# A change to a kernel

A Trainium2 kernel in Tile. Each change is traced through the code before it is run; then its result is given, and at the end why.

## The inputs

The reference program's inputs, by name, type and shape:

~~~text
x: float32 [8, 96, 64, 64]
L0_conv_ln1_w: float32 [96]
L0_conv_ln1_b: float32 [96]
L0_conv_in_proj_w: float32 [384, 96]
L0_conv_conv_w: float32 [192, 1, 3, 3]
L0_conv_conv_b: float32 [192]
L0_conv_x_proj_w: float32 [4, 38, 192]
L0_conv_dt_projs_w: float32 [4, 192, 6]
L0_conv_dt_projs_b: float32 [4, 192]
L0_conv_A_logs: float32 [4, 192, 16]
L0_conv_Ds: float32 [4, 192]
L0_conv_out_norm_w: float32 [192]
L0_conv_out_norm_b: float32 [192]
L0_conv_out_proj_w: float32 [96, 192]
L0_conv_skip_scale: float32 [96]
L0_conv_skip_scale2: float32 [96]
L0_conv_ln2_w: float32 [96]
L0_conv_ln2_b: float32 [96]
L0_conv_cab1_w: float32 [32, 96, 3, 3]
L0_conv_cab1_b: float32 [32]
L0_conv_cab2_w: float32 [96, 32, 3, 3]
L0_conv_cab2_b: float32 [96]
L0_conv_ca1_w: float32 [3, 96]
L0_conv_ca1_b: float32 [3]
L0_conv_ca2_w: float32 [96, 3]
L0_conv_ca2_b: float32 [96]
L1_attn_Wqkv: float32 [96, 288]
L1_attn_bqkv: float32 [288]
L1_attn_Wff: float32 [96, 96]
L1_attn_bff: float32 [96]
L1_ffn_W1: float32 [384, 96]
L1_ffn_b1: float32 [384]
L1_ffn_W2: float32 [96, 384]
L1_ffn_b2: float32 [96]
~~~

## The kernel

This version passes the check below. Parts that the changes do not touch are left out, as marked.

~~~python
from contextlib import ExitStack
from itertools import chain
import concourse.bass as bass
import concourse.tile as tile
from concourse import mybir
from concourse.masks import make_identity
from concourse._compat import with_exitstack
F32 = mybir.dt.float32
F16 = mybir.dt.float16
F8 = mybir.dt.float8e5
AF = mybir.ActivationFunctionType
ALU = mybir.AluOpType
AX = mybir.AxisListType
PSUM = bass.MemoryType.PSUM
DRAM = bass.MemoryType.DRAM
ENG = mybir.EngineType
B, C, HW = 8, 96, 64
L = HW * HW
DI, N, R = 192, 16, 6
T = 512
NC = L // T
G = 4
XD = 2 * (R + 2 * N)
HID = 384
W2 = HW + 2
WORK = 14
HB = 6
RATE = 1.125
LAG = (None, None)
@with_exitstack
def kernel_body(ctx: ExitStack, tc: tile.TileContext, a, out):
    nc = tc.nc
    P = 128
    ctx.enter_context(tc.manual_schedule(engines={ENG.PE, ENG.Activation, ENG.DVE, ENG.Pool, ENG.SP}))
    wp = ctx.enter_context(tc.tile_pool(name="weights", bufs=1))
    dram = ctx.enter_context(tc.tile_pool(name="scratch", bufs=2, space=DRAM))
    psum = ctx.enter_context(tc.tile_pool(name="psum", bufs=1, space=PSUM))
    BANKS = {"da": 3, "dt": 1, "f": 2, "y01": 1, "y2": 1}
    def bank(tag, name):
        return psum.tile([P, T], F32, tag=tag, name=name, bufs=BANKS[tag])
    ident = wp.tile([P, P], F32, name="ident")
    make_identity(nc, ident)
    def const(shape, value, name):
        t = wp.tile(shape, F32, name=name)
        nc.vector.memset(t, value)
        return t
# ... lines 47 to 49 left out
    def centering(n, m, diagonal, name):
        t = wp.tile([n, n if diagonal else P], F32, name=name)
        if diagonal:
            nc.vector.tensor_scalar(t, ident[:n, :n], 1.0 / m, None, ALU.subtract)
        else:
            nc.vector.memset(t, -1.0 / m)
        return t
# ... lines 57 to 60 left out
    halves = wp.tile([P, 64], F32, name="halves")
# ... lines 62 to 64 left out
    for base, mult, step in ((0, 1, -16), (15, -1, 16)):
        nc.gpsimd.affine_select(
            out=heads, in_=heads, compare_op=ALU.is_ge, fill=0.0, base=base,
            pattern=[[step, 6], [0, 16]], channel_multiplier=mult,
        )
    def into(t, src):
        nc.sync.dma_start(t, src)
        return t
    def load(name, shape):
        return into(wp.tile(shape, F32, name="w_" + name), a[name])
    xp_a = wp.tile([P, 2, XD], F32, name="xp_a")
    xp_b = wp.tile([P, 2, XD], F32, name="xp_b")
    cb_a = wp.tile([P, 1], F32, name="cb_a")
    cb_b = wp.tile([P, 1], F32, name="cb_b")
# ... lines 79 to 84 left out
    dt_w = wp.tile([P, 3, P], F32, name="dt_w")
# ... lines 86 to 91 left out
    wb = (load("wout01", [P, C]), wp.tile([P, C], F32, name="wout2"))
    wy = (wp.tile([P, C], F32, name="wy_a"), wp.tile([64, C], F32, name="wy_b"))
    skip2 = load("skip_scale2", [C, 1])
    cab1_b = wp.tile([P, 1], F32, name="cab1_b")
    for q in range(4):
        into(cab1_b[32 * q : 32 * q + 32], a["cab1_b"])
    cab2_w = wp.tile([C, 3, C], F32, name="cab2_w")
# ... lines 99 to 107 left out
    taps = wp.tile([C + 1, 9, DI], F32, name="taps")
    wz = wp.tile([C + 1, DI], F32, name="wz")
    cab1_w = wp.tile([C + 1, 9, 32], F32, name="cab1_w")
    dskip = wp.tile([C, C], F32, name="dskip")
    dd_a, dd_b = wp.tile([P, P], F32, name="dd_a"), wp.tile([64, 64], F32, name="dd_b")
    q8 = {}
    with tc.tile_pool(name="raw", bufs=1) as rp:
        def raw(name, shape):
            return into(rp.tile(shape, F32, name="raw_" + name), a[name])
        def quantized(name, shape, pool):
            q8[name] = pool.tile(shape, F8, name="q8_" + name)
            nc.vector.tensor_copy(q8[name], raw(name, shape), saturate=False)
            return q8[name]
        def widened(name, shape):
            t = wp.tile(shape, F32, name=name)
            nc.vector.tensor_copy(t, quantized(name, shape, rp))
            return t
# ... lines 125 to 127 left out
        def affine(w, b, srcs):
            m = rp.tile([C, C + 1], F32, name=w + "_m")
            nc.vector.tensor_scalar(m[:, 0:C], ident[:C, :C], raw(w, [C, 1]), None, ALU.mult)
            nc.vector.tensor_copy(m[:, C : C + 1], raw(b, [C, 1]))
            for dst, src in srcs:
                ps = bank("f", "fold")[: C + 1, : src.shape[1]]
                nc.tensor.matmul(ps, m, src, start=True, stop=True)
                nc.vector.tensor_copy(dst, ps)
        win_x = raw("win_x", [C, 3, P])
        wx0 = rp.tile([C, DI], F32, name="wx0")
        nc.vector.tensor_copy(wx0.rearrange("c (j d) -> c j d", j=3), win_x[:, :, 0:64])
        wx = rp.tile([C + 1, DI], F32, name="wx")
# ... lines 140 to 142 left out
        cwd = dram.tile([9, DI], F32, name="cwd", bufs=1)
        for j in range(3):
            into(cwd[:, 64 * j : 64 * j + 64], a["conv_w"][0:64, j, :].rearrange("p k -> k p"))
        cw = into(rp.tile([C + 1, 9, DI], F32, name="cw"), cwd.unsqueeze(0).to_broadcast([C + 1, 9, DI]))
        nc.vector.tensor_tensor(taps, cw, wx.unsqueeze(1).to_broadcast([C + 1, 9, DI]), ALU.mult)
        nc.vector.tensor_scalar(dskip, ident[:C, :C], raw("skip_scale", [C, 1]), None, ALU.mult)
        for name, dst, n in (("ds01", dd_a, P), ("ds2", dd_b, 64)):
            total = rp.tile([n, 1], F32, name="sum_" + name)
# ... lines 151 to 156 left out
        on_b2 = rp.tile([P, 1], F32, name="on_b2")
        for h in range(2):
            into(on_b2[64 * h : 64 * h + 64], a["on_b2"])
        nc.vector.tensor_scalar(wb[0], wb[0], raw("on_b01", [P, 1]), None, ALU.mult)
        nc.vector.tensor_scalar(wb[1], wb[1], on_b2, None, ALU.mult)
    pad = [wp.tile([C + 1, 8, W2], F32, name=f"pad{i}") for i in range(2)]
    for t in pad:
        nc.gpsimd.memset(t, 0.0)
        nc.gpsimd.memset(t[C : C + 1, :, 1 : HW + 1], 1.0)
    gm = wp.tile([P, 8, W2], F32, name="gm")
    nc.gpsimd.memset(gm, 0.0)
    dts = [wp.tile([P, T], F32, name=f"dts{i}") for i in range(2)]
    for t in dts:
        nc.vector.memset(t, 1.0)
    xnd = dram.tile([C + 1, W2, W2], F32, name="xnd", bufs=1)
    xld = dram.tile([C + 1, W2, W2], F32, name="xld", bufs=1)
    mid = dram.tile([32, W2, W2], F32, name="mid", bufs=1)
# ... lines 174 to 176 left out
    gram = wp.tile([C + 1, C + 1], F32, name="gram")
    totals = wp.tile([C, NC], F32, name="totals")
    sp = ctx.enter_context(tc.tile_pool(name="scan", bufs=2))
    fp = ctx.enter_context(tc.tile_pool(name="side", bufs=1))
    def work(name, p=P):
        return fp.tile([P, T], F32, tag="w", name=name, bufs=WORK)[:p]
    def windowed(ap):
        return ap.rearrange("p (w i j) -> p i w j", w=8, i=8)
    def raster(ap):
        return ap.rearrange("p (i w j) -> p i w j", i=8, w=8)
    def square(ap):
        return ap.rearrange("p (r w) -> p r w", r=8)
    def columns(ap, c):
        return ap.rearrange("p (h w i j) -> p w h j i", h=8, w=8, i=8)[:, c]
    def scanned(ap):
        return ap.rearrange("p (h j i) -> p h j i", h=8, j=8)
    def transposed(ap):
        return ap.rearrange("p (w i j) -> p w j i", w=8, i=8)
    def to_columns(t, c):
        return t.rearrange("d (w h e) -> d h w e", w=8, h=8)[:, c]
    def by_window(ap):
        return ap.rearrange("p (w e) -> p w e", w=8)
    def inner(im, r0):
        return im[:, r0 + 1 : r0 + 9, 1 : HW + 1]
    def rows2(img, r):
        return into(fp.tile([C + 1, 18, W2], F32, tag="im", name="im", bufs=2), img[:, r : r + 18, :])
    def inv_std(v, sign=1.0):
        r = work("rstd", C)
        nc.scalar.activation(r, v, AF.Ln, bias=eps[:C, :], scale=sign)
        nc.scalar.activation(r, r, AF.Exp, scale=-0.5)
        return r
    def norm(src):
        d = bank("f", "ctr")[:C, :]
        nc.tensor.matmul(d, cen_c, src, start=True, stop=True)
        yield from LAG
        sq = work("sq", C)
        nc.scalar.activation(sq, d, AF.Square)
        yield
        v = bank("f", "var")[:C, :]
        nc.tensor.matmul(v, ones_c, sq, start=True, stop=True)
        yield from LAG
        r = inv_std(v)
        yield from LAG
        return d, r
    def table(name):
        nc.scalar.preload_act_table_set(name)
    def front(b, s):
        s["zd"] = dram.tile([DI, L], F32, tag="zd", name="zd")
        s["base"] = dram.tile([C, L], F32, tag="base", name="base")
        s["u"] = [dram.tile([DI, L], F32, tag=f"u{p}", name=f"u{p}") for p in range(2)]
        s["y"] = [dram.tile([DI, L], F32, tag=f"y{p}", name=f"y{p}") for p in range(2)]
        s["xd"] = [dram.tile([XD, L], F32, tag=f"xd{p}", name=f"xd{p}") for p in range(2)]
        def xload(c):
            return into(work("x", C), a["x"][b, :, bass.ts(c, T)])
        x = xload(0)
        yield from LAG
        for c in range(NC):
            ahead = xload(c + 1) if c + 1 < NC else None
            d, r = yield from norm(x)
            xn = pad[c % 2]
            nc.vector.tensor_tensor(xn[0:C, :, 1 : HW + 1], square(d), square(r), ALU.mult)
            yield
            nc.sync.dma_start(xnd[:, 1 + 8 * c : 9 + 8 * c, :], xn)
            x = ahead
        yield
        def conv(jobs, lo, n):
            for k0 in range(0, 9, 3):
                for k in range(k0, k0 + 3):
                    dy, dx = divmod(k, 3)
                    for ps, im, r0 in jobs:
                        nc.tensor.matmul(
                            ps, taps[:, k, lo : lo + n], im[:, r0 + dy : r0 + dy + 8, dx : dx + HW],
                            start=k == 0, stop=k == 8,
                        )
                yield
        def silu(pre):
            table("silu_and_others")
            nc.scalar.activation(pre, pre, AF.Silu)
            table("natural_log_exp_and_others")
        def spill(dst, cs, pre):
            for q in range(2):
                nc.sync.dma_start(dst[0:P, cs[q]], pre[:, q, :])
                nc.sync.dma_start(dst[P:DI, cs[q]], pre[64 * q : 64 * q + 64, 2, :])
        for c0 in range(0, NC, 2):
            cs = (bass.ts(c0, T), bass.ts(c0 + 1, T))
            half = (slice(0, 64), slice(64, P))
            im = rows2(xnd, 8 * c0)
            x = [xload(c0), xload(c0 + 1)]
            pre = fp.tile([P, 3, T], F32, tag="pre", name="prez")
            yield from LAG
            for q in range(2):
                ps = bank("f", "z")
                nc.tensor.matmul(ps, wz[:, 0:P], inner(im, 8 * q), start=True, stop=True)
                yield from LAG
                nc.scalar.copy(pre[:, q, :], ps)
            ps = bank("f", "z")
            for q in range(2):
                nc.tensor.matmul(ps[half[q], :], wz[:, P:DI], inner(im, 8 * q), start=True, stop=True)
            yield from LAG
            nc.scalar.copy(pre[:, 2, :], ps)
            silu(pre)
            yield from LAG
            spill(s["zd"], cs, pre)
            for q in range(2):
                ps = bank("f", "base")[:C, :]
                nc.tensor.matmul(ps, dskip, x[q], start=True, stop=False)
                nc.tensor.matmul(ps, wb[0], pre[:, q, :], start=False, stop=False)
                nc.tensor.matmul(ps, wb[1][half[q], :], pre[half[q], 2, :], start=False, stop=True)
                yield from LAG
                ev = work("ev", C)
                nc.scalar.copy(ev, ps)
                yield
                nc.sync.dma_start(s["base"][:, cs[q]], ev)
            pre = fp.tile([P, 3, T], F32, tag="pre", name="preu")
            for q in range(2):
                ps = bank("f", "conv")
                yield from conv([(ps, im, 8 * q)], 0, P)
                yield
                nc.scalar.activation(windowed(pre[:, q, :]), raster(ps), AF.Identity, bias=cb_a)
            ps = bank("f", "conv")
            yield from conv([(ps[half[q], :], im, 8 * q) for q in range(2)], P, 64)
# ... lines 298 to 302 left out
            for i in range(3):
                col = work("col")
                nc.scalar.copy(scanned(col), transposed(pre[:, i, :]))
                yield from LAG
                for q, d in ((i, slice(0, P)),) if i < 2 else ((0, slice(P, DI)), (1, slice(P, DI))):
                    src = col if i < 2 else col[half[q]]
                    nc.sync.dma_start(to_columns(s["u"][1][d], c0 + q), by_window(src))
            for q in range(2):
                for p in range(2):
                    ps = bank("f", "xdbl")[:XD, :]
                    nc.tensor.matmul(ps, xp_a[:, p, :], pre[:, q, :], start=True, stop=False)
                    nc.tensor.matmul(ps, xp_b[half[q], p, :], pre[half[q], 2, :], start=False, stop=True)
                    yield from LAG
                    ev = work("ev", XD)
                    if p:
                        nc.scalar.copy(scanned(ev), transposed(ps))
                        yield
                        nc.sync.dma_start(to_columns(s["xd"][1], c0 + q), by_window(ev))
                    else:
                        nc.scalar.copy(ev, ps)
                        yield
                        nc.sync.dma_start(s["xd"][0][:, cs[q]], ev)
        yield
    def back_end(b, s):
        x1d = dram.tile([C, L], F32, tag="x1d", name="x1d", bufs=1)
        td = dram.tile([C, L], F32, tag="td", name="td", bufs=1)
        lnd = dram.tile([C + 1, L], F32, tag="lnd", name="lnd", bufs=1)
        def fetch(c):
            cs = bass.ts(c, T)
            return (
                into(work("ya"), s["y"][0][0:P, cs]), into(work("yb", 64), s["y"][0][P:DI, cs]),
                into(work("za"), s["zd"][0:P, cs]), into(work("zb", 64), s["zd"][P:DI, cs]),
                into(work("bs", C), s["base"][:, cs]),
            )
        def gated(c, got, ahead):
            ya, yb, za, zb, base = got
            sq, yz = (work("sqa"), work("sqb", 64)), (work("yza"), work("yzb", 64))
            for i, (n, w, z) in enumerate(((P, (cen_aa, cen_x[0:64, 0:P]), za), (64, (cen_x[:, 0:64], cen_bb), zb))):
                ps = bank("f", "dy")[:n, :]
                nc.tensor.matmul(ps, w[0], ya, start=True, stop=False)
                nc.tensor.matmul(ps, w[1], yb, start=False, stop=True)
                yield from LAG
                nc.scalar.activation(raster(sq[i]), windowed(ps), AF.Square)
                nc.vector.tensor_tensor(raster(yz[i]), windowed(ps), raster(z), ALU.mult)
                yield
            v = bank("f", "var")[:C, :]
            for i, n in enumerate((P, 64)):
                nc.tensor.matmul(v, cen_x[:n, 0:C], sq[i], start=i == 0, stop=i == 1)
            yield from LAG
            r = inv_std(v, -1.0)
            yield
            ps = bank("f", "attn")[:C, :]
            for i in range(2):
                nc.tensor.matmul(ps, wy[i], yz[i], start=i == 0, stop=i == 1)
            ahead.append(fetch(c + 1) if c + 1 < NC else None)
            yield from LAG
            x1 = work("x1", C)
            nc.vector.tensor_tensor(x1, ps, r, ALU.mult)
            nc.vector.tensor_tensor(x1, x1, base, ALU.add)
            yield
            nc.sync.dma_start(x1d[:, bass.ts(c, T)], x1)
            d, r = yield from norm(x1)
            xl = pad[c % 2]
            nc.vector.tensor_tensor(xl[0:C, :, 1 : HW + 1], square(d), square(r), ALU.mult)
            yield
            nc.sync.dma_start(xld[:, 1 + 8 * c : 9 + 8 * c, :], xl)
        def first_conv(h):
            im = [rows2(xld, 32 * h + 16 * i) for i in range(2)]
            yield from LAG + LAG
            ps = bank("f", "cab1")
            for k in range(9):
                dy, dx = divmod(k, 3)
                for q in range(4):
                    nc.tensor.matmul(
                        ps[32 * q : 32 * q + 32, :], cab1_w[:, k, :],
                        im[q // 2][:, 8 * (q % 2) + dy : 8 * (q % 2) + dy + 8, dx : dx + HW],
                        start=k == 0, stop=k == 8, tile_position=(0, 32 * q),
                    )
                yield
            yield
            table("gelu_and_others")
            nc.scalar.activation(gm[:, :, 1 : HW + 1], square(ps), AF.Gelu, bias=cab1_b)
            table("natural_log_exp_and_others")
            yield from LAG
            for q in range(4):
                r = 32 * h + 8 * q + 1
                nc.sync.dma_start(mid[:, r : r + 8, :], gm[32 * q : 32 * q + 32])
            yield
        for _ in range(14):
            yield
        got = fetch(0)
        yield from LAG
        for c in range(NC):
            ahead = []
            yield from gated(c, got, ahead)
            got = ahead[0]
            if c == 4:
                yield from first_conv(0)
        yield from first_conv(1)
        def shifted(c):
            full = fp.tile([C, 8, W2], F32, tag="m3", name="m3", bufs=2)
            for dy in range(3):
                into(full[32 * dy : 32 * dy + 32], mid[:, 8 * c + dy : 8 * c + dy + 8, :])
            return full
        m3 = shifted(0)
        yield from LAG + LAG
        for c in range(NC):
            ahead = shifted(c + 1) if c + 1 < NC else None
            ps = bank("f", "cab2")[:C, :]
            for dx in range(3):
                nc.tensor.matmul(ps, cab2_w[:, dx, :], m3[:, :, dx : dx + HW], start=dx == 0, stop=dx == 2)
            yield from LAG
            t = work("t", C)
            nc.scalar.activation(t, ps, AF.Identity, bias=cab2_b)
            yield
            nc.vector.tensor_reduce(totals[:, c : c + 1], t, AX.X, ALU.add)
            nc.sync.dma_start(td[:, bass.ts(c, T)], t)
            m3 = ahead
        def tx(c):
            cs = bass.ts(c, T)
            return into(work("t", C), td[:, cs]), into(work("x1", C), x1d[:, cs])
        ahead = tx(0)
        mean = fp.tile([C, 1], F32, tag="mean", name="mean")
        nc.vector.tensor_reduce(mean, totals, AX.X, ALU.add)
        nc.vector.tensor_scalar(mean, mean, 1.0 / L, None, ALU.mult)
        ps = bank("f", "ca1")[:3, 0:1]
        nc.tensor.matmul(ps, ca1_w, mean, start=True, stop=True)
        yield from LAG
        hid = fp.tile([3, 1], F32, tag="hid", name="hid")
        nc.scalar.activation(hid, ps, AF.Relu, bias=ca1_b)
        yield
        ps = bank("f", "ca2")[:C, 0:1]
        nc.tensor.matmul(ps, ca2_w, hid, start=True, stop=True)
        yield from LAG
        gate = fp.tile([C, 1], F32, tag="gate", name="gate")
        nc.scalar.activation(gate, ps, AF.Exp, bias=ca2_b, scale=-1.0)
# ... lines 439 to 442 left out
        for c in range(NC):
            t, x1 = ahead
            ahead = tx(c + 1) if c + 1 < NC else None
            nc.scalar.activation(x1, x1, AF.Copy, scale=skip2)
            yield
            nc.vector.scalar_tensor_tensor(t, t, gate, x1, ALU.mult, ALU.add)
            yield
            nc.sync.dma_start(x1d[:, bass.ts(c, T)], t)
            d, r = yield from norm(t)
            ln = work("ln", C + 1)
            nc.gpsimd.memset(ln[C : C + 1, :], 1.0)
            nc.vector.tensor_tensor(ln[0:C, :], d, r, ALU.mult)
            yield
            nc.sync.dma_start(lnd[:, bass.ts(c, T)], ln)
            ps = bank("f", "lnt")
            for i in range(4):
                nc.tensor.transpose(
                    ps[:, i * (C + 1) : (i + 1) * (C + 1)], ln[:, bass.ts(i, P)], ident[: C + 1, : C + 1]
                )
            yield from LAG
# ... lines 463 to 470 left out
            if c == 0:
                nc.vector.tensor_copy(gram, ps)
            else:
                nc.vector.tensor_tensor(gram, ps, gram, ALU.add)
        def lt(c):
            cs = bass.ts(c, T)
            return into(work("ln", C + 1), lnd[:, cs]), into(work("t", C), x1d[:, cs])
        ahead = lt(0)
        last = gram
        for w, lhs, n, name in (
            (wkv[:, 0:C], gram, C + 1, "gk"), (None, wkv[:, C : 2 * C], C, "vk"),
            (wff, None, C, "kvf"), (None, wq, C + 1, "qkvf"),
        ):
            ps = bank("f", name)[:n, :C]
            nc.tensor.matmul(ps, last if lhs is None else lhs, last if w is None else w, start=True, stop=True)
            yield from LAG
            last = fp.tile([n, C], F32, tag=name, name=name)
# ... lines 488 to 492 left out
        for c in range(NC):
# ... lines 494 to 501 left out
            x8 = fp.tile([C, T], F8, tag="x8", name="x8")
            nc.vector.tensor_tensor(x8, d, r, ALU.mult, saturate=False)
            yield
            h16 = fp.tile([P, 3, T], F16, tag="h16", name="h16")
            h8 = fp.tile([P, 3, T], F8, tag="h8", name="h8")
            for f in range(3):
                ps = bank("f", "ff1")
                nc.tensor.matmul(ps, w1[:, bass.ts(f, P)], x8, start=True, stop=True)
                yield from LAG
                nc.scalar.copy(h16[:, f, :], ps)
                nc.scalar.activation(h16[:, f, :], h16[:, f, :], AF.Relu, bias=b1[:, f : f + 1])
            yield
            nc.scalar.activation(h8, h16, AF.Copy, saturate=False)
            yield
            ps = bank("f", "ff2")[:C, :]
            for f in range(3):
                nc.tensor.matmul(ps, w2[:, f, :], h8[:, f, :], start=f == 0, stop=f == 2)
            yield from LAG
            o16 = fp.tile([C, T], F16, tag="o16", name="o16")
            nc.scalar.copy(o16, ps)
            nc.scalar.activation(o16, o16, AF.Identity, bias=b2)
            yield
            nc.gpsimd.tensor_tensor(t, t, o16, ALU.add)
            yield from LAG
            nc.sync.dma_start(out[b, :, bass.ts(c, T)], t)
        yield
    def states(u, what, g):
        t = sp.tile([P, G, T], F32, tag="bc"[what], name="bc"[what])
        r0 = u.back * (XD // 2) + what * N + g * 2 * G
        src = u.s["xd"][u.pair][r0 : r0 + 2 * G, bass.ts(u.c, T)].rearrange("(m h) l -> h m l", h=2)
        for h in range(2):
            nc.sync.dma_start(t[64 * h : 64 * h + 64], src[h].unsqueeze(0).to_broadcast([64, G, T]))
        u.bc[what, g] = t
    def fetched(u):
        cs = bass.ts(u.c, T)
        r0 = u.back * (XD // 2) + 2 * N
        u.dts = dts[u.i % 2][32 * u.k : 32 * u.k + R + 1]
        nc.sync.dma_start(u.dts[0:R, :], u.s["xd"][u.pair][r0 : r0 + R, cs])
        u.du = sp.tile([P, 3, T], F32, tag="du", name="du")
        u.delta = sp.tile([P, 3, T], F32, tag="delta", name="delta")
        for h in range(2):
            nc.sync.dma_start(
                u.du[64 * h : 64 * h + 64], u.s["u"][u.pair][:, cs].rearrange("(j d) l -> d j l", j=3)
            )
    def steps(u, j):
        ps = bank("dt", "dt")
        nc.tensor.matmul(ps, dt_w[32 * u.k : 32 * u.k + R + 1, j, :], u.dts, start=True, stop=True)
        yield from LAG
        e = sp.tile([P, T], F32, tag="e", name="e")
        nc.scalar.activation(e, ps, AF.Abs)
        nc.scalar.activation(e, e, AF.Exp, scale=-1.0)
        yield
        nc.scalar.activation(e, e, AF.Ln, bias=one)
        yield from LAG
        nc.vector.scalar_tensor_tensor(u.delta[:, j, :], ps, 0.0, e, ALU.max, ALU.add)
        nc.gpsimd.tensor_tensor(u.du[:, j, :], u.delta[:, j, :], u.du[:, j, :], ALU.mult)
    def ahead_of(u):
        fetched(u)
        yield from LAG + LAG
        for j in range(3):
            yield from steps(u, j)
    class Unit:
        pass
    units = []
    for b in range(out.shape[0]):
        s = {"b": b}
        for pair in (1, 0):
# ... lines 569 to 575 left out
    TILES = [(g, j) for g in range(2) for j in range(3)]
    def inputs(u, n):
        g, j = TILES[n]
        hb = u.hb[n] = sp.tile([P, G, T], F32, tag="hb", name="hb", bufs=HB)
        nc.gpsimd.tensor_tensor(hb, u.bc[0, g], u.du[:, j, :].unsqueeze(1).to_broadcast([P, G, T]), ALU.mult)
    def before(u):
        src = u.s["u"][1] if u.k == 1 else u.s["y"][u.pair]
        cs = bass.ts(u.c, T)
        u.plain = [
            into(sp.tile([n, T], F32, tag=f"u{n}", name=f"u{n}", bufs=1), src[lo : lo + n, cs])
            for lo, n in ((0, P), (P, 64))
        ]
    def sums(u, ns):
        if ns[0] == 0:
            u.p = (bank("y01", "p01"), bank("y2", "p2"))
        at = (u.p[0][0:64, :], u.p[0][64:128, :], u.p[1][0:64, :])
        for m in range(G):
            for n in ns:
                g, j = TILES[n]
                nc.tensor.matmul(
                    at[j], halves, u.hb[n][:, m, :], start=g == 0 and m == 0, stop=False, skip_group_check=True
                )
        if ns[-1] == 5:
            mine = (dd_a, dd_b) if u.k == 1 else (ident, ident[0:64, 0:64])
            for ps, w, x in zip((u.p[0], u.p[1][0:64, :]), mine, u.plain):
                nc.tensor.matmul(ps, w, x, start=False, stop=True, skip_group_check=True)
    def gather(u):
        yt = []
        for ps, n in ((u.p[0], P), (u.p[1][0:64, :], 64)):
            t = work("yt", n)
            if u.k == 3:
                nc.scalar.copy(transposed(t), scanned(ps))
            else:
                nc.scalar.copy(t, ps)
            yt.append(t)
        return yt
    def put(u, yt):
        dst = u.s["y"][1 if u.k == 1 else 0]
        for t, d in zip(yt, (slice(0, P), slice(P, DI))):
            if u.k == 3:
                nc.sync.dma_start(to_columns(dst[d], u.c), by_window(t))
            else:
                nc.sync.dma_start(dst[d, bass.ts(u.c, T)], t)
    def drained(*steps):
        for g in steps:
            for _ in g:
                pass
    table("natural_log_exp_and_others")
    drained(front(0, units[0].s))
    drained(ahead_of(units[0]))
    for what in range(2):
        for g in range(2):
            states(units[0], what, g)
    inputs(units[0], 0)
    inputs(units[0], 1)
    side, coming, carry, credit = iter(()), iter(()), None, 0.0
    old = None
    kept = []
    for u in units:
        last = units[u.i - 1] if u.i else None
        after = units[u.i + 1] if u.i + 1 < len(units) else None
        if u.new:
            drained(side)
            b = u.s["b"]
            side = chain(
                back_end(b - 1, last.s) if b else (), front(b + 1, units[u.i + 32].s) if after and b + 1 < out.shape[0] else ()
            )
        if after:
            if after.new:
                drained(side)
            coming = ahead_of(after)
        if u.start:
            carry = sp.tile([P, 24], F32, tag="carry", name="carry")
        for n, (g, j) in enumerate(TILES):
            hb, at = u.hb[n], 0 if u.back else T - 1
            banked = n % 2 == 0
            for m in range(G):
# ... lines 653 to 662 left out
                if banked:
                    nc.vector.tensor_tensor(hb[:, m, :], da, u.bc[1, g][:, m, :], ALU.mult)
                    kept.append(lambda col=col, da=da, at=at: nc.scalar.copy(col, da[:, at : at + 1]))
                else:
                    kept.append(lambda: None)
                if m == 1:
                    if old:
                        old()
                        old = None
                    if n + 2 < 6:
                        inputs(u, n + 2)
                    elif after:
                        inputs(after, n - 4)
                if m == 2:
                    if n == 3:
                        sums(u, (0, 1))
                    elif n == 4:
                        sums(u, (2,))
                    elif n == 0 and last:
                        sums(last, (3, 4))
                    elif n == 1 and last:
                        sums(last, (5,))
                if m == 3:
                    if n == 1:
                        if last:
                            states(u, 1, 1)
                        if after:
                            states(after, 0, 0)
                    elif n == 2:
                        if last:
                            put(last, last.yt)
                    elif n == 3:
                        before(u)
                    elif n == 4 and after:
                        states(after, 0, 1)
                        states(after, 1, 0)
                if m == 0 and n == 2 and last:
                    last.yt = gather(last)
                next(coming, None)
                credit += RATE
                while credit >= 1:
                    credit -= 1
                    next(side, None)
            if not banked:
                def old(u=u, g=g, j=j, hb=hb, carry=carry, at=at):
                    nc.scalar.copy(
                        carry[:, 8 * j + g * G : 8 * j + g * G + G].unsqueeze(2), hb[:, :, at : at + 1]
                    )
                    nc.gpsimd.tensor_tensor(hb, hb, u.bc[1, g], ALU.mult)
        drained(coming)
    old()
    sums(u, (3, 4))
    sums(u, (5,))
    put(u, gather(u))
    drained(side)
    drained(back_end(out.shape[0] - 1, u.s))
def _layouts(i):
    import numpy as np
    def conv(name):
        return np.asarray(i["L0_conv_" + name])
    def twice(v):
        v = v.reshape(v.shape[:-1] + (3, 1, 64))
        return np.broadcast_to(v, v.shape[:-2] + (2, 64)).reshape(v.shape[:-3] + (3, 128))
    w_in = conv("in_proj_w")
    xp = conv("x_proj_w")
    xp = np.concatenate([xp[:, R:], xp[:, :R]], axis=1)
    xp = np.stack([np.concatenate([xp[p], xp[p + 2]], axis=0) for p in range(2)])
    al = conv("A_logs").reshape(4, 3, 64, 8, 2)
    ds = conv("Ds").T
    wqkv, bqkv = np.asarray(i["L1_attn_Wqkv"]), np.asarray(i["L1_attn_bqkv"])
    aug = np.concatenate([wqkv, bqkv[None]], axis=0)
    col = lambda v: np.asarray(v).reshape(-1, 1)
    return {
        "x": np.asarray(i["x"]).reshape(B, C, L),
        "ln1_w": col(conv("ln1_w")), "ln1_b": col(conv("ln1_b")),
        "win_x": twice(w_in[:DI].T), "win_z": w_in[DI:].T,
        "conv_w": twice(conv("conv_w").reshape(DI, 9).T).transpose(2, 1, 0),
        "conv_b": twice(conv("conv_b")).T,
        "x_proj": xp.reshape(2, XD, 3, 64).transpose(3, 0, 2, 1),
        "dt_w": twice(conv("dt_projs_w").transpose(2, 0, 1)),
        "dt_b": twice(conv("dt_projs_b")).transpose(2, 0, 1),
        "a_logs": al.transpose(4, 2, 0, 1, 3).reshape(128, 4, 3, 8),
        "ds01": ds[:128], "ds2": ds[128:],
        "on_w01": col(conv("out_norm_w")[:128]), "on_w2": col(conv("out_norm_w")[128:]),
        "on_b01": col(conv("out_norm_b")[:128]), "on_b2": col(conv("out_norm_b")[128:]),
        "wout01": conv("out_proj_w").T[:128], "wout2": conv("out_proj_w").T[128:],
        "skip_scale": col(conv("skip_scale")), "skip_scale2": col(conv("skip_scale2")),
        "ln2_w": col(conv("ln2_w")), "ln2_b": col(conv("ln2_b")),
        "cab1_w": conv("cab1_w").reshape(32, C, 9).transpose(1, 2, 0), "cab1_b": col(conv("cab1_b")),
        "cab2_w": conv("cab2_w").reshape(C, 32, 9).transpose(1, 2, 0), "cab2_b": col(conv("cab2_b")),
        "ca1_w": conv("ca1_w").T, "ca1_b": col(conv("ca1_b")),
        "ca2_w": conv("ca2_w").T, "ca2_b": col(conv("ca2_b")),
        "wkv": aug[:, C:], "wq": aug[:, :C].T,
        "wff": i["L1_attn_Wff"], "bff": col(i["L1_attn_bff"]),
        "w1": np.asarray(i["L1_ffn_W1"]).T,
        "w2": np.asarray(i["L1_ffn_W2"]).T.reshape(3, 128, C).transpose(1, 0, 2),
        "b1": np.asarray(i["L1_ffn_b1"]).reshape(3, 128).T, "b2": col(i["L1_ffn_b2"]),
    }
def kernel(**inputs):
# ... lines 762 to 766 left out
    for name, v in _layouts(inputs).items():
        v = np.ascontiguousarray(v)
        arrays[f"in_{name}_dram"] = v
        args[name] = nc.dram_tensor(f"in_{name}_dram", v.shape, mybir.dt.from_np(v.dtype), kind="ExternalInput").ap()
    out = nc.dram_tensor("out_0_dram", (B, C, HW * HW), F32, kind="ExternalOutput").ap()
# ... lines 772 to 776 left out
~~~

## The check

Each version is built for the chip and then run in the instruction-level simulator with its race detector on. The run must end, and the outputs must be finite and agree with the reference within bounds. A version can fail by a data race, a semaphore race, a deadlock, NaN or inf, wrong values, a read of memory that it has not written, or a refusal by the build. The simulator fills memory that was never written with NaN and refuses most reads of bytes that still belong to an earlier tile. Tile gives a tile its slot at its first write; tiles of one tag take their slots in the order in which the code first writes them, while other ready work may be reordered; a deadlock over slots is found when the kernel is built. The race detector takes semaphore waits and drains, with what follows from them, as order. Queue order serves between TensorE's matmuls and transposes, except in the row-tile case below; on another engine it does not order a compute instruction's write after an earlier compute instruction's read, whatever the distance. It also counts as data races, when nothing orders them, two engines on one PSUM bank and 32-partition quadrant, reads included; two matmuls from different row tiles of one tiling mode into one bank and quadrant; and two Pool instructions in which different Q7 cores both read or both write the same 16 partitions, the cores being counted from each operand's start partition. A wait on an engine's compute instruction covers its earlier compute instructions. Most reads of SBUF or PSUM bytes last written under another tensor's name are refused, padding included.

## Change 1, to the kernel above

~~~diff
--- before.py
+++ after.py
@@ -22,11 +22,14 @@
 G = 4
 XD = 2 * (R + 2 * N)
 HID = 384
+SETTLE = (None,) * 10
+WAIT = (None,) * 12
 W2 = HW + 2
 WORK = 14
 HB = 6
-RATE = 1.125
-LAG = (None, None)
+HOLD = 4
+RATE = 1.75
+LAG = (None,) * 3
 @with_exitstack
 def kernel_body(ctx: ExitStack, tc: tile.TileContext, a, out):
     nc = tc.nc
@@ -70,6 +73,14 @@
     def into(t, src):
         nc.sync.dma_start(t, src)
         return t
+    clock, stores = [0], []
+    def store(dst, src):
+        stores.append((clock[0] + HOLD, dst, src))
+    def tick():
+        clock[0] += 1
+        while stores and stores[0][0] <= clock[0]:
+            _, dst, src = stores.pop(0)
+            nc.sync.dma_start(dst, src)
     def load(name, shape):
         return into(wp.tile(shape, F32, name="w_" + name), a[name])
     xp_a = wp.tile([P, 2, XD], F32, name="xp_a")
@@ -163,6 +174,9 @@
     for t in pad:
         nc.gpsimd.memset(t, 0.0)
         nc.gpsimd.memset(t[C : C + 1, :, 1 : HW + 1], 1.0)
+    lns = [wp.tile([C + 1, T], F32, name=f"ln{i}") for i in range(2)]
+    for t in lns:
+        nc.gpsimd.memset(t, 1.0)
     gm = wp.tile([P, 8, W2], F32, name="gm")
     nc.gpsimd.memset(gm, 0.0)
     dts = [wp.tile([P, T], F32, name=f"dts{i}") for i in range(2)]
@@ -200,11 +214,11 @@
         return im[:, r0 + 1 : r0 + 9, 1 : HW + 1]
     def rows2(img, r):
         return into(fp.tile([C + 1, 18, W2], F32, tag="im", name="im", bufs=2), img[:, r : r + 18, :])
-    def inv_std(v, sign=1.0):
-        r = work("rstd", C)
+    def inv_std(r, v, sign=1.0):
         nc.scalar.activation(r, v, AF.Ln, bias=eps[:C, :], scale=sign)
+        yield
         nc.scalar.activation(r, r, AF.Exp, scale=-0.5)
-        return r
+        yield from LAG
     def norm(src):
         d = bank("f", "ctr")[:C, :]
         nc.tensor.matmul(d, cen_c, src, start=True, stop=True)
@@ -215,8 +229,8 @@
         v = bank("f", "var")[:C, :]
         nc.tensor.matmul(v, ones_c, sq, start=True, stop=True)
         yield from LAG
-        r = inv_std(v)
-        yield from LAG
+        r = work("rstd", C)
+        yield from inv_std(r, v)
         return d, r
     def table(name):
         nc.scalar.preload_act_table_set(name)
@@ -229,14 +243,13 @@
         def xload(c):
             return into(work("x", C), a["x"][b, :, bass.ts(c, T)])
         x = xload(0)
-        yield from LAG
+        yield from WAIT
         for c in range(NC):
             ahead = xload(c + 1) if c + 1 < NC else None
             d, r = yield from norm(x)
             xn = pad[c % 2]
             nc.vector.tensor_tensor(xn[0:C, :, 1 : HW + 1], square(d), square(r), ALU.mult)
-            yield
-            nc.sync.dma_start(xnd[:, 1 + 8 * c : 9 + 8 * c, :], xn)
+            store(xnd[:, 1 + 8 * c : 9 + 8 * c, :], xn)
             x = ahead
         yield
         def conv(jobs, lo, n):
@@ -255,20 +268,24 @@
             table("natural_log_exp_and_others")
         def spill(dst, cs, pre):
             for q in range(2):
-                nc.sync.dma_start(dst[0:P, cs[q]], pre[:, q, :])
-                nc.sync.dma_start(dst[P:DI, cs[q]], pre[64 * q : 64 * q + 64, 2, :])
+                store(dst[0:P, cs[q]], pre[:, q, :])
+                store(dst[P:DI, cs[q]], pre[64 * q : 64 * q + 64, 2, :])
+        half = (slice(0, 64), slice(64, P))
+        def pair(c0):
+            return rows2(xnd, 8 * c0), [xload(c0), xload(c0 + 1)]
+        yield from SETTLE
+        ahead = pair(0)
+        yield from WAIT
         for c0 in range(0, NC, 2):
             cs = (bass.ts(c0, T), bass.ts(c0 + 1, T))
-            half = (slice(0, 64), slice(64, P))
-            im = rows2(xnd, 8 * c0)
-            x = [xload(c0), xload(c0 + 1)]
+            im, x = ahead
             pre = fp.tile([P, 3, T], F32, tag="pre", name="prez")
-            yield from LAG
             for q in range(2):
                 ps = bank("f", "z")
                 nc.tensor.matmul(ps, wz[:, 0:P], inner(im, 8 * q), start=True, stop=True)
                 yield from LAG
                 nc.scalar.copy(pre[:, q, :], ps)
+                yield
             ps = bank("f", "z")
             for q in range(2):
                 nc.tensor.matmul(ps[half[q], :], wz[:, P:DI], inner(im, 8 * q), start=True, stop=True)
@@ -277,6 +294,7 @@
             silu(pre)
             yield from LAG
             spill(s["zd"], cs, pre)
+            yield
             for q in range(2):
                 ps = bank("f", "base")[:C, :]
                 nc.tensor.matmul(ps, dskip, x[q], start=True, stop=False)
@@ -285,8 +303,8 @@
                 yield from LAG
                 ev = work("ev", C)
                 nc.scalar.copy(ev, ps)
-                yield
-                nc.sync.dma_start(s["base"][:, cs[q]], ev)
+                store(s["base"][:, cs[q]], ev)
+            ahead = pair(c0 + 2) if c0 + 2 < NC else None
             pre = fp.tile([P, 3, T], F32, tag="pre", name="preu")
             for q in range(2):
                 ps = bank("f", "conv")
@@ -306,7 +324,7 @@
                 yield from LAG
                 for q, d in ((i, slice(0, P)),) if i < 2 else ((0, slice(P, DI)), (1, slice(P, DI))):
                     src = col if i < 2 else col[half[q]]
-                    nc.sync.dma_start(to_columns(s["u"][1][d], c0 + q), by_window(src))
+                    store(to_columns(s["u"][1][d], c0 + q), by_window(src))
             for q in range(2):
                 for p in range(2):
                     ps = bank("f", "xdbl")[:XD, :]
@@ -316,12 +334,10 @@
                     ev = work("ev", XD)
                     if p:
                         nc.scalar.copy(scanned(ev), transposed(ps))
-                        yield
-                        nc.sync.dma_start(to_columns(s["xd"][1], c0 + q), by_window(ev))
+                        store(to_columns(s["xd"][1], c0 + q), by_window(ev))
                     else:
                         nc.scalar.copy(ev, ps)
-                        yield
-                        nc.sync.dma_start(s["xd"][0][:, cs[q]], ev)
+                        store(s["xd"][0][:, cs[q]], ev)
         yield
     def back_end(b, s):
         x1d = dram.tile([C, L], F32, tag="x1d", name="x1d", bufs=1)
@@ -349,26 +365,23 @@
             for i, n in enumerate((P, 64)):
                 nc.tensor.matmul(v, cen_x[:n, 0:C], sq[i], start=i == 0, stop=i == 1)
             yield from LAG
-            r = inv_std(v, -1.0)
-            yield
             ps = bank("f", "attn")[:C, :]
             for i in range(2):
                 nc.tensor.matmul(ps, wy[i], yz[i], start=i == 0, stop=i == 1)
             ahead.append(fetch(c + 1) if c + 1 < NC else None)
-            yield from LAG
+            r = work("rstd", C)
+            yield from inv_std(r, v, -1.0)
             x1 = work("x1", C)
             nc.vector.tensor_tensor(x1, ps, r, ALU.mult)
             nc.vector.tensor_tensor(x1, x1, base, ALU.add)
-            yield
-            nc.sync.dma_start(x1d[:, bass.ts(c, T)], x1)
+            store(x1d[:, bass.ts(c, T)], x1)
             d, r = yield from norm(x1)
             xl = pad[c % 2]
             nc.vector.tensor_tensor(xl[0:C, :, 1 : HW + 1], square(d), square(r), ALU.mult)
-            yield
-            nc.sync.dma_start(xld[:, 1 + 8 * c : 9 + 8 * c, :], xl)
+            store(xld[:, 1 + 8 * c : 9 + 8 * c, :], xl)
         def first_conv(h):
             im = [rows2(xld, 32 * h + 16 * i) for i in range(2)]
-            yield from LAG + LAG
+            yield from WAIT
             ps = bank("f", "cab1")
             for k in range(9):
                 dy, dx = divmod(k, 3)
@@ -379,35 +392,34 @@
                         start=k == 0, stop=k == 8, tile_position=(0, 32 * q),
                     )
                 yield
-            yield
+            yield from LAG
             table("gelu_and_others")
             nc.scalar.activation(gm[:, :, 1 : HW + 1], square(ps), AF.Gelu, bias=cab1_b)
             table("natural_log_exp_and_others")
             yield from LAG
             for q in range(4):
                 r = 32 * h + 8 * q + 1
-                nc.sync.dma_start(mid[:, r : r + 8, :], gm[32 * q : 32 * q + 32])
-            yield
-        for _ in range(14):
+                store(mid[:, r : r + 8, :], gm[32 * q : 32 * q + 32])
+            yield
+        for _ in range(32):
             yield
         got = fetch(0)
-        yield from LAG
+        yield from WAIT
         for c in range(NC):
             ahead = []
             yield from gated(c, got, ahead)
             got = ahead[0]
-            if c == 4:
+            if c == 5:
                 yield from first_conv(0)
-        yield from first_conv(1)
         def shifted(c):
             full = fp.tile([C, 8, W2], F32, tag="m3", name="m3", bufs=2)
             for dy in range(3):
                 into(full[32 * dy : 32 * dy + 32], mid[:, 8 * c + dy : 8 * c + dy + 8, :])
             return full
         m3 = shifted(0)
-        yield from LAG + LAG
+        yield from WAIT
         for c in range(NC):
-            ahead = shifted(c + 1) if c + 1 < NC else None
+            ahead = shifted(c + 1) if c + 1 < NC and c != 2 else None
             ps = bank("f", "cab2")[:C, :]
             for dx in range(3):
                 nc.tensor.matmul(ps, cab2_w[:, dx, :], m3[:, :, dx : dx + HW], start=dx == 0, stop=dx == 2)
@@ -416,11 +428,17 @@
             nc.scalar.activation(t, ps, AF.Identity, bias=cab2_b)
             yield
             nc.vector.tensor_reduce(totals[:, c : c + 1], t, AX.X, ALU.add)
-            nc.sync.dma_start(td[:, bass.ts(c, T)], t)
+            store(td[:, bass.ts(c, T)], t)
+            if c == 2:
+                yield from first_conv(1)
+                yield from SETTLE
+                ahead = shifted(c + 1)
+                yield from WAIT
             m3 = ahead
         def tx(c):
             cs = bass.ts(c, T)
             return into(work("t", C), td[:, cs]), into(work("x1", C), x1d[:, cs])
+        yield from SETTLE
         ahead = tx(0)
         mean = fp.tile([C, 1], F32, tag="mean", name="mean")
         nc.vector.tensor_reduce(mean, totals, AX.X, ALU.add)
@@ -446,14 +464,11 @@
             nc.scalar.activation(x1, x1, AF.Copy, scale=skip2)
             yield
             nc.vector.scalar_tensor_tensor(t, t, gate, x1, ALU.mult, ALU.add)
-            yield
-            nc.sync.dma_start(x1d[:, bass.ts(c, T)], t)
+            store(x1d[:, bass.ts(c, T)], t)
             d, r = yield from norm(t)
-            ln = work("ln", C + 1)
-            nc.gpsimd.memset(ln[C : C + 1, :], 1.0)
+            ln = lns[c % 2]
             nc.vector.tensor_tensor(ln[0:C, :], d, r, ALU.mult)
-            yield
-            nc.sync.dma_start(lnd[:, bass.ts(c, T)], ln)
+            store(lnd[:, bass.ts(c, T)], ln)
             ps = bank("f", "lnt")
             for i in range(4):
                 nc.tensor.transpose(
@@ -475,6 +490,7 @@
         def lt(c):
             cs = bass.ts(c, T)
             return into(work("ln", C + 1), lnd[:, cs]), into(work("t", C), x1d[:, cs])
+        yield from SETTLE
         ahead = lt(0)
         last = gram
         for w, lhs, n, name in (
@@ -509,21 +525,23 @@
                 nc.tensor.matmul(ps, w1[:, bass.ts(f, P)], x8, start=True, stop=True)
                 yield from LAG
                 nc.scalar.copy(h16[:, f, :], ps)
+                yield
                 nc.scalar.activation(h16[:, f, :], h16[:, f, :], AF.Relu, bias=b1[:, f : f + 1])
             yield
             nc.scalar.activation(h8, h16, AF.Copy, saturate=False)
-            yield
+            yield from LAG
             ps = bank("f", "ff2")[:C, :]
             for f in range(3):
                 nc.tensor.matmul(ps, w2[:, f, :], h8[:, f, :], start=f == 0, stop=f == 2)
             yield from LAG
             o16 = fp.tile([C, T], F16, tag="o16", name="o16")
             nc.scalar.copy(o16, ps)
+            yield
             nc.scalar.activation(o16, o16, AF.Identity, bias=b2)
             yield
             nc.gpsimd.tensor_tensor(t, t, o16, ALU.add)
             yield from LAG
-            nc.sync.dma_start(out[b, :, bass.ts(c, T)], t)
+            store(out[b, :, bass.ts(c, T)], t)
         yield
     def states(u, what, g):
         t = sp.tile([P, G, T], F32, tag="bc"[what], name="bc"[what])
@@ -538,7 +556,6 @@
         u.dts = dts[u.i % 2][32 * u.k : 32 * u.k + R + 1]
         nc.sync.dma_start(u.dts[0:R, :], u.s["xd"][u.pair][r0 : r0 + R, cs])
         u.du = sp.tile([P, 3, T], F32, tag="du", name="du")
-        u.delta = sp.tile([P, 3, T], F32, tag="delta", name="delta")
         for h in range(2):
             nc.sync.dma_start(
                 u.du[64 * h : 64 * h + 64], u.s["u"][u.pair][:, cs].rearrange("(j d) l -> d j l", j=3)
@@ -546,18 +563,21 @@
     def steps(u, j):
         ps = bank("dt", "dt")
         nc.tensor.matmul(ps, dt_w[32 * u.k : 32 * u.k + R + 1, j, :], u.dts, start=True, stop=True)
-        yield from LAG
+        yield
+        yield
         e = sp.tile([P, T], F32, tag="e", name="e")
         nc.scalar.activation(e, ps, AF.Abs)
+        yield
         nc.scalar.activation(e, e, AF.Exp, scale=-1.0)
         yield
         nc.scalar.activation(e, e, AF.Ln, bias=one)
-        yield from LAG
+        yield
         nc.vector.scalar_tensor_tensor(u.delta[:, j, :], ps, 0.0, e, ALU.max, ALU.add)
+        yield
         nc.gpsimd.tensor_tensor(u.du[:, j, :], u.delta[:, j, :], u.du[:, j, :], ALU.mult)
+        yield
     def ahead_of(u):
-        fetched(u)
-        yield from LAG + LAG
+        u.delta = sp.tile([P, 3, T], F32, tag="delta", name="delta")
         for j in range(3):
             yield from steps(u, j)
     class Unit:
@@ -599,29 +619,24 @@
             mine = (dd_a, dd_b) if u.k == 1 else (ident, ident[0:64, 0:64])
             for ps, w, x in zip((u.p[0], u.p[1][0:64, :]), mine, u.plain):
                 nc.tensor.matmul(ps, w, x, start=False, stop=True, skip_group_check=True)
-    def gather(u):
-        yt = []
-        for ps, n in ((u.p[0], P), (u.p[1][0:64, :], 64)):
-            t = work("yt", n)
-            if u.k == 3:
-                nc.scalar.copy(transposed(t), scanned(ps))
-            else:
-                nc.scalar.copy(t, ps)
-            yt.append(t)
-        return yt
-    def put(u, yt):
-        dst = u.s["y"][1 if u.k == 1 else 0]
-        for t, d in zip(yt, (slice(0, P), slice(P, DI))):
-            if u.k == 3:
-                nc.sync.dma_start(to_columns(dst[d], u.c), by_window(t))
-            else:
-                nc.sync.dma_start(dst[d, bass.ts(u.c, T)], t)
+    def gather(u, i):
+        ps, d = ((u.p[0], slice(0, P)), (u.p[1][0:64, :], slice(P, DI)))[i]
+        t = work("yt", ps.shape[0])
+        dst = u.s["y"][1 if u.k == 1 else 0][d]
+        if u.k == 3:
+            nc.scalar.copy(transposed(t), scanned(ps))
+            store(to_columns(dst, u.c), by_window(t))
+        else:
+            nc.scalar.copy(t, ps)
+            store(dst[:, bass.ts(u.c, T)], t)
     def drained(*steps):
         for g in steps:
             for _ in g:
-                pass
+                tick()
     table("natural_log_exp_and_others")
-    drained(front(0, units[0].s))
+    drained(front(0, units[0].s), iter((None,) * HOLD))
+    fetched(units[0])
+    fetched(units[1])
     drained(ahead_of(units[0]))
     for what in range(2):
         for g in range(2):
@@ -641,8 +656,6 @@
                 back_end(b - 1, last.s) if b else (), front(b + 1, units[u.i + 32].s) if after and b + 1 < out.shape[0] else ()
             )
         if after:
-            if after.new:
-                drained(side)
             coming = ahead_of(after)
         if u.start:
             carry = sp.tile([P, 24], F32, tag="carry", name="carry")
@@ -666,39 +679,41 @@
                 else:
                     kept.append(lambda: None)
                 if m == 1:
-                    if old:
-                        old()
-                        old = None
                     if n + 2 < 6:
                         inputs(u, n + 2)
                     elif after:
                         inputs(after, n - 4)
-                if m == 2:
-                    if n == 3:
-                        sums(u, (0, 1))
-                    elif n == 4:
-                        sums(u, (2,))
-                    elif n == 0 and last:
+                    if old:
+                        old()
+                        old = None
+                at_slot = 4 * n + m
+                if at_slot == 16:
+                    sums(u, (0, 1))
+                elif at_slot == 18:
+                    sums(u, (2,))
+                elif last:
+                    if at_slot == 2:
                         sums(last, (3, 4))
-                    elif n == 1 and last:
+                    elif at_slot == 10:
                         sums(last, (5,))
-                if m == 3:
-                    if n == 1:
-                        if last:
-                            states(u, 1, 1)
-                        if after:
-                            states(after, 0, 0)
-                    elif n == 2:
-                        if last:
-                            put(last, last.yt)
-                    elif n == 3:
-                        before(u)
-                    elif n == 4 and after:
+                    elif at_slot in (12, 13):
+                        gather(last, at_slot - 12)
+                    elif at_slot == 7:
+                        states(u, 1, 1)
+                if at_slot == 19:
+                    before(u)
+                if after:
+                    if at_slot == 8:
+                        states(after, 0, 0)
+                    elif at_slot == 20:
                         states(after, 0, 1)
                         states(after, 1, 0)
-                if m == 0 and n == 2 and last:
-                    last.yt = gather(last)
+                    elif at_slot == 21 and u.i + 2 < len(units):
+                        if units[u.i + 2].new:
+                            drained(side, iter((None,) * HOLD))
+                        fetched(units[u.i + 2])
                 next(coming, None)
+                tick()
                 credit += RATE
                 while credit >= 1:
                     credit -= 1
@@ -713,9 +728,10 @@
     old()
     sums(u, (3, 4))
     sums(u, (5,))
-    put(u, gather(u))
+    gather(u, 0)
+    gather(u, 1)
     drained(side)
-    drained(back_end(out.shape[0] - 1, u.s))
+    drained(back_end(out.shape[0] - 1, u.s), iter((None,) * HOLD))
 def _layouts(i):
     import numpy as np
     def conv(name):
~~~

### Trace

1. The diff in order.
- Constants: `SETTLE` 10, `WAIT` 12, `HOLD` 4, `RATE` 1.75, `LAG` 3.
- `store`/`tick`: a FIFO of deferred SP DMAs, due 4 ticks after registration.
- `lns`: two new [97, 512] F32 tiles in `weights`.
- `inv_std` becomes a generator and takes `r`.
- `front`: stores of `xnd`, `zd`, `base`, `u`, `xd` are deferred; `pair(c0)` prefetches `im` and two `x`.
- `back_end`: stores of `x1d`, `xld`, `mid`, `td`, `lnd`, `out` are deferred; `first_conv(0)` moves to c == 5, `first_conv(1)` into the cab2 loop after c == 2; the opening delay becomes 32.
- `steps`, `ahead_of`, `fetched`: loads run two units ahead, `delta` moves, yields are added.
- `gather`/`put` merge and store late.
- The main loop is re-slotted by `at_slot`; `inputs` comes before `old()`.
- The tail flushes with `HOLD` ticks.

2. Clock arithmetic. Each slot calls `tick()` once, then runs one or two side steps. A unit gives 24 × 1.75 = 42 steps, so credit returns to 0 at each unit. A store made inside side work is issued at the fourth following tick, at most about 8 side steps later. In `drained`, each yield is one tick. A wait of 10 yields spans at least 5 slots, so `SETTLE` covers `HOLD`.

3. Does any DRAM read precede its deferred write in the code? `xnd`: the last store is followed by `yield` and `SETTLE`, 11 steps, then `pair(0)`. `td`: `SETTLE` stands before `tx(0)`. `x1d` and `lnd`: `SETTLE` stands before `lt(0)`. In the loop, `tx(c + 1)` reads chunk c+1 while only chunk c is being rewritten. All are issued in order, and Tile then orders load after store by semaphore.

4. `xld` and `mid`. `first_conv(0)` reads rows 0..33; row 33 belongs to chunk 4, stored at the end of `gated(4)`. The whole of `gated(5)` lies between, well over 11 steps. `first_conv(1)` reads rows 32..65 after all eight chunks. `shifted(2)` needs `mid` rows 16..25, all from half 0. `shifted(3)` needs row 33 (dy = 2: 26..33), from half 1. The code sets `ahead` to None at c == 2, runs `first_conv(1)`, `SETTLE`, then `shifted(c + 1)`. At c = 3 the ordinary prefetch resumes. Rows agree.

5. Is y complete before `before(u)` or `fetch(0)`? `gather(last, 0)` is at slot 12, before that slot's tick, so its store issues at slot 15; the second issues at slot 16. `before(u)` is at slot 19, later even if the next direction starts on the chunk just finished. The unit list is partly left out, but this bound holds for any order. `back_end` reaches `fetch(0)` at its 33rd step: 1.75(s+1) ≥ 33 gives s = 18. That is after slot 16, so chunk 0 is covered even when the last unit writes it.

6. Persistent SBUF sources of late stores. A `norm` is 3+1+3+1+3 = 11 yields. `pad[c % 2]` is rewritten two chunks, at least 22 steps, after its store was registered. `lns[c % 2]` likewise; row 96 stays 1.0 from the memset and only rows 0..95 are rewritten, so `ln` rows 0..96 are all written before the transpose. `gm` is rewritten by the second `first_conv` far after the first half's stores.

7. Tag `pre` has one buffer. Can `preu` be written while the deferred `zd` stores are still unissued, giving a cycle? From `spill` to the first `preu` activation: 1 + 3 + 3 + 3 + 1 = 11 steps, at least 5 ticks, and the stores issue at 4. From the `preu` spill to the next `prez`, the column and xdbl loops give over 20 steps. The exact line of that spill is left out, but the printed column and xdbl loops follow it. No cycle there.

8. Tag `w`, 14 buffers. A fixed rotation would already close on itself in the passing code (`base`, then `x1` 14 tiles later, `x1` written before `base` is read). Slots therefore come from a free pool, as the stated slot rule allows, and the live count decides. `gated` start: 5 fetched, 4 of sq/yz, 2 `yt` = 11. After the prefetch: `base`, 5, `rstd`, `x1`, 2 `yt` = 10. `front` late: 2 `x`, 3 `col`, about 3 `ev`, 2 `yt` = 10. Below 14 everywhere found.

9. `hb`, 6 buffers. Allocation at slot 1: last's 3, 4, 5 plus 0, 1 plus new 2 = 6. Slot 5: 5, 0, 1, 2, 3 = 5. Slot 9: last 5 (summed at slot 10) plus 0..3 plus 4 = 6. Slot 13: 0..5 = 6. Slot 17: 0 and 1 were summed at 16, so 2..5 plus new = 5. Slot 21: 2 was summed at 18, leaving 3, 4, 5, next 0, next 1 = 5. It fits exactly, and each freeing `sums` comes earlier in the code. `inputs` before `old()` at slot 1 still finds its sixth buffer.

10. Other two-buffer tags. `c`: `states(u, 1, 1)` at 7 follows `old` at 1, the last reader of last's. `states(after, 1, 0)` at 20 follows `old` at 9 and slots 8..11. `b`: bc[0,0] is last read at slot 1 and refilled at 8; bc[0,1] is last read at 13 and refilled at 20. `du`: u's last reader is `inputs(u, 5)` at 13, and `fetched(u+2)` is at 21. `delta`: first write at step 6 of `coming`, when only u's is live. `im`: current plus prefetched = 2.

11. Is `coming` in time? A step has 7 yields, so `du` j = 0, 1, 2 are ready at slots 6, 13, 20. `inputs(after, 0)` is at 17, `inputs(after, 1)` at 21, and j = 2 at slot 1 of the next unit. `dts[i % 2]` is overwritten at slot 21, after the unit's reads one unit earlier. Every unit is fetched once: 0 and 1 up front, then i+2.

12. Batch change. With u+2 new, `drained(side, iter((None,) * HOLD))` flushes `front` before `fetched`. `states(after, 0, 0)` for a new unit comes one unit later. The final `yield` plus 4 ticks flush `out`.

13. PSUM. In `gated`, `v` now lives across the `attn` bank: two `f` banks, the tag's limit, with nothing else of that tag between. `gather` reads at 12 and 13; the next `y01` write is at 16 and `y2` at 18. `dt` is released at step 6 and rewritten at step 8.

14. Pool memsets: `lns[0]` (start 0) follows `pad[1][96:97]`, whose core is counted from partition 96. Could that be a Q7 race? In the passing version `gm`, also from start 0, follows the very same instruction and is accepted, so the build orders that pair shape. The Trainium skill requires a wait for cross-core reads; which wait the build adds is not visible. Slight doubt stays.

15. Space: `scan` is 114880 bytes; `side` about 56300; printed `weights` about 27200 plus 4096 for `lns`. Sum about 202500, against 224 − 16 = about 208 KiB (the Trainium skill's SBUF page). The margin is about 10 KiB and some weight tiles are left out, so the total cannot be closed.

16. Weighing. No fault was found. The riskiest new access is the deferred y store against `fetch(0)`, closed by `for _ in range(32)` (slot 18 against 16). The deferred `spill` from the single `pre` buffer is closed by 11 steps. The residual risks are SBUF space and slot pressure. The forecast is a pass.

Verdict before the run: it passes the check (chance of passing: 82 in 100).

### Result

The version passed the check. It also gave the right result on a Trainium2 chip.

## Why change 1 passed

A near version produced NaN or inf:

~~~text
NonfiniteError: xd1_13253 has 384 nan elements, 12.5%
~~~

From that version to this one:

~~~diff
--- before.py
+++ after.py
@@ -23,4 +23,5 @@
 XD = 2 * (R + 2 * N)
 HID = 384
+SETTLE = (None,) * 10
 WAIT = (None,) * 12
 W2 = HW + 2
@@ -28,5 +29,5 @@
 HB = 6
 HOLD = 4
-RATE = 1.6
+RATE = 1.75
 LAG = (None,) * 3
 @with_exitstack
@@ -273,5 +274,5 @@
         def pair(c0):
             return rows2(xnd, 8 * c0), [xload(c0), xload(c0 + 1)]
-        yield from (None,) * HOLD
+        yield from SETTLE
         ahead = pair(0)
         yield from WAIT
@@ -431,5 +432,5 @@
             if c == 2:
                 yield from first_conv(1)
-                yield from (None,) * HOLD
+                yield from SETTLE
                 ahead = shifted(c + 1)
                 yield from WAIT
@@ -438,5 +439,5 @@
             cs = bass.ts(c, T)
             return into(work("t", C), td[:, cs]), into(work("x1", C), x1d[:, cs])
-        yield from (None,) * HOLD
+        yield from SETTLE
         ahead = tx(0)
         mean = fp.tile([C, 1], F32, tag="mean", name="mean")
@@ -490,5 +491,5 @@
             cs = bass.ts(c, T)
             return into(work("ln", C + 1), lnd[:, cs]), into(work("t", C), x1d[:, cs])
-        yield from (None,) * HOLD
+        yield from SETTLE
         ahead = lt(0)
         last = gram
@@ -710,5 +711,5 @@
                     elif at_slot == 21 and u.i + 2 < len(units):
                         if units[u.i + 2].new:
-                            drained(side)
+                            drained(side, iter((None,) * HOLD))
                         fetched(units[u.i + 2])
                 next(coming, None)
~~~

The easiest place to break is the hand-over to a new batch. `fetched(units[u.i + 2])` reads `xd` for a unit whose `front` may have just ended inside `drained`. `front` registers its last `xd[1]` store (chunk 7), then makes one final `yield`. That gives one `tick()`, while the store is due 4 ticks after registration. The flush `iter((None,) * HOLD)` supplies four more, so the store is issued before the read.

The near version had plain `drained(side)`. Its message fits exactly. `fetched` reads 6 × 512 = 3072 elements, and 384 is 12.5% of that, or 6 rows × 64. `to_columns(..., c0 + q)` puts one chunk's data into 64 columns of each 512. So one chunk's `xd[1]` store was missing, likely chunk 7's. The preceding `xd[0]` store gets exactly 4 ticks and is issued.

The rule comes from the code: Tile orders a load only behind a store already issued in the code, and a deferred store is not yet there. `RATE` 1.6 likely left `side` unfinished at that slot; whether 1.75 finishes it is not run separately.

`SETTLE` closes a similar gap before `shifted(3)`: 11 steps span at least 5 ticks, where 5 steps at 1.6 span about 3. No message shows that gap failing.

The trace in hindsight. The forecast was right. Step 12 named the place: where `front` ends inside `drained`, the added flush issues its last stores before `fetched`. It did not count that `front` alone leaves only one tick, and step 16 named other accesses as riskiest, though the near version broke at step 12's place. Step 4 placed `SETTLE` correctly before `shifted(c + 1)`. The result settles the doubts left open: the Pool memset pair of step 14, the SBUF total of step 15, which rested on left-out weight tiles, and the slot pressure of step 8. Step 7 also leaned on a left-out spill line, and the pass agrees with it.

To carry over. When stores are deferred by a tick count, count the ticks from each producer's last registered store to the first load of those bytes in code order, especially where a generator is drained to its end.
